# A change to a kernel

A Trainium2 kernel in raw Bass. Each change is traced through the code before it is run; then its result is given, and at the end why.

## The inputs

From the reference program:

~~~python
kernel_name = 'mk_early_fusion_embed_d1_tok_img512_r4_fb93b4'
~~~

The reference program's inputs, by name, type and shape:

~~~text
x: float32 [16, 1, 128, 128]
x_txt: int32 [16, 77]
mask_BS_f1_0: float32 [16, 77]
L0_tok_W1_w: float32 [128, 256]
L0_tok_W1_b: float32 [128]
L0_tok_W1_sw: float32 [128, 256]
L0_tok_W1_sb: float32 [128]
L0_tok_W2_w: float32 [128, 256]
L0_tok_W2_b: float32 [128]
L0_tok_W2_sw: float32 [128, 256]
L0_tok_W2_sb: float32 [128]
L0_tok_W3_w: float32 [128, 128]
L0_tok_W3_b: float32 [128]
L0_tok_eps_in1: float32 [256]
L0_tok_eps_out1: float32 [128]
L0_tok_eps_in2: float32 [256]
L0_tok_eps_out2: float32 [128]
L0_txt_item_emb: float32 [100001, 128]
L0_txt_pos_emb: float32 [200, 128]
L0_txt_Wq: float32 [4, 128, 128]
L0_txt_bq: float32 [4, 128]
L0_txt_Wk: float32 [4, 128, 128]
L0_txt_bk: float32 [4, 128]
L0_txt_Wv: float32 [4, 128, 128]
L0_txt_bv: float32 [4, 128]
L0_txt_Wo: float32 [4, 128, 128]
L0_txt_bo: float32 [4, 128]
L0_txt_ln1_g: float32 [4, 128]
L0_txt_ln1_b: float32 [4, 128]
L0_txt_ln2_g: float32 [4, 128]
L0_txt_ln2_b: float32 [4, 128]
L0_txt_W1: float32 [4, 128, 512]
L0_txt_b1: float32 [4, 512]
L0_txt_W2: float32 [4, 512, 128]
L0_txt_b2: float32 [4, 128]
L0_txt_lnf_g: float32 [128]
L0_txt_lnf_b: float32 [128]
L0_attn_w_qkv: float32 [384, 128]
L0_attn_b_qkv: float32 [384]
L0_attn_w_u: float32 [128, 128]
L0_attn_b_u: float32 [128]
L0_attn_w_out: float32 [128, 128]
L0_attn_b_out: float32 [128]
L0_ffn_gate_w: float32 [16, 128]
L0_ffn_expert_bias: float32 [16]
L0_ffn_shared_gate_up: float32 [256, 128]
L0_ffn_shared_down: float32 [128, 128]
L0_ffn_expert_gate_up: float32 [16, 256, 128]
L0_ffn_expert_down: float32 [16, 128, 128]
~~~

## The kernel

This version passes the check below. Parts that the changes do not touch are left out, as marked.

~~~python
from contextlib import ExitStack
import numpy as np
import concourse.bass as bass
from concourse import mybir
F32 = mybir.dt.float32
BF16 = mybir.dt.bfloat16
I32 = mybir.dt.int32
U32 = mybir.dt.uint32
ALU = mybir.AluOpType
ACT = mybir.ActivationFunctionType
AX = mybir.AxisListType
P = 128
D = 128
B = 16
NH, HD = 8, 16
VW = HD + 1
LAYERS = 4
S_IMG, S_TXT = 64, 77
S_ALL = S_IMG + S_TXT
K_JOINT = S_ALL // 2 + 1
IMG_TILES = B * S_IMG // P
TXT_TOKENS = B * S_TXT
TXT_TILES = -(-TXT_TOKENS // P)
TILES = IMG_TILES + TXT_TILES
LAST_ROWS = TXT_TOKENS - (TXT_TILES - 1) * P
COLS = TILES * P
T0 = IMG_TILES * P
FF = 4
E = 16
CHUNK_TILES = 3
CHUNK = CHUNK_TILES * P
CHUNKS = TILES // CHUNK_TILES
EPS = 1e-5
FAR = -1e30
Q_SCALE = 1.0 / np.sqrt(HD)
EXP_CAP = 30.0
def groups_of(first, count):
    return [(t, min(4, first + count - t)) for t in range(first, first + count, 4)]
TXT_GROUPS = groups_of(IMG_TILES, TXT_TILES)
ALL_GROUPS = groups_of(0, TILES)
NG = len(TXT_GROUPS)
NA = len(ALL_GROUPS)
C_ID, C_CAUSAL, C_JOINT, C_MASKL, C_HEAD, C_POS = 0, 128, 205, 276, 353, 361
C_IOTA = 489
C_ALL = 505
PAD_ROW = 96
V_G1, V_B1, V_BQ, V_BK, V_G2, V_B2, V_BF = 0, 1, 2, 3, 4, 5, 6
V_ALL = 10
R_BV, R_BO, R_B2 = 0, 128, 256
JV_BQ, JV_BK, JV_BU = 0, 1, 2
JR_BV, JR_BO, JR_W3B, JR_FG, JR_FB, JR_EB = 0, 128, 256, 384, 512, 640
JR_ALL = 656
# ... lines 53 to 57 left out
    def __init__(self, l):
        self.l = l
    def __call__(self, k):
        return self.l * B + k
    def group(self, g):
        return self.l * (B // 4) + g
# ... lines 64 to 70 left out
def build(nc, a, out):
    ctx = ExitStack()
    with ctx:
        def sb(name, shape, dt=F32):
            return ctx.enter_context(nc.sbuf_tensor(name, shape, dt))
        def sem(name):
            return ctx.enter_context(nc.semaphore(name))
        const = sb("const", [P, C_ALL])
        ident = const[:, C_ID:C_ID + P]
# ... lines 80 to 86 left out
        eps_t = sb("eps_t", [P, TILES])
        half_t = sb("half_t", [P, TILES])
        x_tok = sb("x_tok", [P, TILES, D])
        x_norm = sb("x_norm", [P, TILES, D])
        hT = sb("hT", [P, COLS])
        qT = sb("qT", [P, COLS])
        kT = sb("kT", [P, COLS])
        uT = sb("uT", [P, COLS])
        ctxT = sb("ctxT", [P, COLS])
# ... lines 96 to 98 left out
        veps = sb("veps", [P, TILES])
        rstd = sb("rstd", [P, TILES])
        k_exp = sb("k_exp", [P, 2, NH * S_TXT])
        v_txt = sb("v_txt", [P, B, NH, VW])
        v_joint = sb("v_joint", [P, B, NH, VW])
        probs = sb("probs", [P, 2, 2, 4 * S_TXT])
        probsT = sb("probsT", [P, 2, 2, 4 * S_TXT])
        pad_in = probsT[:].rearrange("p a b k -> p (a b k)")
        neg_max = sb("neg_max", [P, 2, NH], BF16)
        r_den = sb("r_den", [P, NH])
        ctx_sb_t = sb("ctx_sb_t", [P, 2, D])
        gelu_t = sb("gelu_t", [P, 2, FF, 512])
        w_qkv_t = sb("w_qkv_t", [P, 3 * D])
        w_o_t = sb("w_o_t", [P, D])
        w_1_t = sb("w_1_t", [P, FF * D])
        w_2_t = sb("w_2_t", [P, FF, D])
        vec = sb("vec", [P, V_ALL])
        row = sb("row", [P, 3 * D])
        jw = sb("jw", [P, 5 * D])
        jvec = sb("jvec", [P, 3])
        jrow = sb("jrow", [P, JR_ALL])
        idx = sb("idx", [P, TXT_TILES], I32)
        patches = sb("patches", [P, 2, T0])
        tok_w = sb("tok_w", [P, 2, 2, D])
        tok_sw = sb("tok_sw", [P, 2, 2, D])
        tok_w3 = sb("tok_w3", [P, D])
        tok_b = sb("tok_b", [P, 4])
        noise = sb("noise", [P, 6 + 2 * D])
        noise_abs = sb("noise_abs", [P, 6 + 2 * D])
        noise_root = sb("noise_root", [P, 6 + 2 * D])
        noise_sign = sb("noise_sign", [P, 6 + 2 * D])
        tok_bn = sb("tok_bn", [P, 2])
        pos_b = sb("pos_b", [P, D])
        w_gu = sb("w_gu", [P, E + 1, 2 * D])
        w_dn = sb("w_dn", [P, E + 1, D])
        w_gate = sb("w_gate", [P, E])
        select = sb("select", [P, E, P])
        aff = sb("aff", [P, TILES, E])
        route = sb("route", [P, TILES, E])
        route2 = sb("route2", [P, TILES, E])
        route3 = sb("route3", [P, TILES, E])
        top8 = sb("top8", [P, TILES, 8])
        place = sb("place", [P, TILES, 8], U32)
        gsum = sb("gsum", [P, TILES])
        gateT = sb("gateT", [P, COLS])
        slots = qT[:].rearrange("p (k s t) -> p k s t", k=3, s=2)
        silu_t, su_t, hg_t = slots[:, 0], slots[:, 1], slots[:, 2]
        oT_t = sb("oT_t", [P, CHUNK])
        ps = ctx.enter_context(nc.psum_tensor("ps", [P, 8, 512], F32))
        s_const = sem("s_const")
        s_tokin = sem("s_tokin")
        s_txtin = sem("s_txtin")
        s_pos = sem("s_pos")
        s_gather = sem("s_gather")
        s_joint = sem("s_joint")
        s_moe = sem("s_moe")
        s_wqkv, s_wo, s_w1, s_w2 = sem("s_wqkv"), sem("s_wo"), sem("s_w1"), sem("s_w2")
        s_vec, s_row = sem("s_vec"), sem("s_row")
        s_zero = sem("s_zero")
# ... lines 158 to 175 left out
        hT_sb = sem("hT_sb")
# ... lines 177 to 179 left out
        bias_added = sem("bias_added")
# ... lines 181 to 194 left out
        w2_psum = sem("w2_psum")
# ... lines 196 to 200 left out
        gates_sb = sem("gates_sb")
        gT_psum = sem("gT_psum")
        gT_sb = sem("gT_sb")
        g_psum, up_psum, gb_psum = sem("g_psum"), sem("up_psum"), sem("gb_psum")
        silu_sb = sem("silu_sb")
        su_sb = sem("su_sb")
        hg_sb = sem("hg_sb")
        d_psum = sem("d_psum")
        oT_sb = sem("oT_sb")
        oT_psum = sem("oT_psum")
        final_sb = sem("final_sb")
# ... lines 212 to 218 left out
        def joint_units():
            units = []
            for b in range(B):
                keys = kview(b % 2, K_JOINT)
                units.append(Unit(S_IMG, S_IMG, b * S_IMG, keys, v_joint[:, b], ident_bf[0:S_IMG, :],
                                  txt_mask[0:S_IMG, 0, 0:S_IMG], (b % 2) * S_IMG, b))
                units.append(Unit(S_TXT, K_JOINT, T0 + b * S_TXT, keys, v_joint[:, b], ident_bf[0:S_TXT, :],
                                  joint_mask[0:S_TXT, :], 2 * S_IMG + (b % 2) * S_TXT, b))
            return units
# ... lines 228 to 230 left out
        def attend_pe(pe, units, at, kexp_at):
            n = len(units)
            for i in range(n + 3):
# ... lines 234 to 286 left out
                if 0 <= i - 3 < n:
# ... lines 288 to 290 left out
                        pe.wait_ge(ctxT_sb, at.group(j // 4))
                    nc.tensor.transpose(ps[:, 7, u.c_off:u.c_off + u.nq], ctx_sb_t[0:u.nq, j % 2, :],
                                        ident[0:u.nq, 0:u.nq]).then_inc(c_psum, 1)
        def attend_act(act, units, at, evict_ctx):
            n = len(units)
            for i in range(n + 3):
                if 0 <= i - 1 < n:
                    u, j = units[i - 1], i - 1
                    act.wait_ge(pTb_psum, at(j + 1))
                    if j >= 2:
                        act.wait_ge(o_psum, at(j - 1))
                    nc.scalar.activation(probsT[0:u.nk, j % 2, 1, 0:4 * u.nq], ps[0:u.nk, 5, 0:4 * u.nq],
                                         ACT.Copy).then_inc(pTb_sb, 1)
                if i < n:
                    u = units[i]
                    act.wait_ge(shifted_psum, at(i + 1))
                    if i >= 2:
                        act.wait_ge(pTb_psum, at(i - 1))
                    nc.scalar.activation(probs[0:u.nq, i % 2, :, 0:4 * u.nk], scores_at(i, u),
                                         ACT.Exp).then_inc(probs_sb, 1)
                if 0 <= i - 3 < n and (i - 3) % 4 == 3:
                    act.wait_ge(c_psum, at(i - 2))
                    evict_ctx((i - 3) // 4)
        def attend_dve(dve, units, at):
            n = len(units)
            for i in range(n + 2):
                if i < n:
# ... lines 318 to 367 left out
        def norm_pool(pool, groups, at):
            for k, (t0, nt) in enumerate(groups):
                s = slice(t0, t0 + nt)
                pool.wait_ge(ln_mv, at(k + 1))
                nc.gpsimd.tensor_tensor(veps[:, s], mv[:, s, 1], eps_t[:, s], ALU.add).then_inc(ln_eps, 1)
                pool.wait_ge(ln_eps, at(k + 1))
                nc.gpsimd.tensor_tensor(rstd[:, s], veps[:, s], half_t[:, s], ALU.pow).then_inc(ln_rstd, 1)
        def norm_pe(pe, groups, xn_at, banks):
            for k, (t0, nt) in enumerate(groups):
                pe.wait_ge(xn_ready, xn_at(k + 1))
                for t in range(t0, t0 + nt):
                    last = nc.tensor.transpose(ps[:, banks[k], (t - t0) * P:(t - t0 + 1) * P],
                                               x_norm[:, t, :], ident)
                last.then_inc(xT_psum, 1)
        def project_tokens(weights, src, t0, nt, b):
            for t in range(t0, t0 + nt):
                last = nc.tensor.matmul(ps[:, b, (t - t0) * P:(t - t0 + 1) * P], src[:, t * P:(t + 1) * P],
                                        weights, start=True, stop=True)
            return last
        def row_of(r, n, rows=P):
            return r[0:rows].unsqueeze(1).broadcast_to([rows, n, r.shape[1]])
        block = ctx.enter_context(nc.Block())
        @block.sync
        def _(sp):
            sp.dma_start(const[:], a["const"]).then_inc(s_const, 16)
            sp.dma_start(idx[:, 0:TXT_TILES - 1],
                         a["tokens"]).then_inc(s_txtin, 16)
            sp.dma_start(idx[0:LAST_ROWS, TXT_TILES - 1:TXT_TILES],
                         a["tokens_end"]).then_inc(s_txtin, 16)
            sp.dma_start(noise[:, 0:6], a["noise_cols"]).then_inc(s_tokin, 16)
            sp.dma_start(noise[:, 6:6 + 2 * D], a["noise_rows"].broadcast_to([P, 2 * D])).then_inc(s_tokin, 16)
            sp.dma_start(tok_w[:].rearrange("p m c o -> p (m c o)"), a["tok_w"]).then_inc(s_tokin, 16)
            sp.dma_start(tok_sw[:].rearrange("p m c o -> p (m c o)"), a["tok_sw"]).then_inc(s_tokin, 16)
            sp.dma_start(tok_w3[:], a["tok_w3"]).then_inc(s_tokin, 16)
            sp.dma_start(tok_b[:], a["tok_b"]).then_inc(s_tokin, 16)
            sp.dma_start(patches[:].rearrange("p c t -> p (c t)"), a["patches"]).then_inc(s_tokin, 16)
            sp.dma_start(jrow[:], a["jrow"].broadcast_to([P, JR_ALL])).then_inc(s_joint, 16)
            sp.dma_start(pad_in[PAD_ROW:PAD_ROW + 1, :], a["pad_row"]).then_inc(s_txtin, 16)
            sp.dma_start(pad_col[0:S_TXT, :], a["pad_col"]).then_inc(s_txtin, 16)
            n9 = (TXT_TILES - 1) * P
            sp.dma_start(x_norm[:, IMG_TILES:TILES - 1, :],
                         a["pos"][0:n9, :].rearrange("(t p) d -> p t d", p=P)).then_inc(s_pos, 16)
            sp.dma_start(x_norm[0:LAST_ROWS, TILES - 1, :], a["pos"][n9:TXT_TOKENS, :]).then_inc(s_pos, 16)
            sp.dma_start(w_qkv_t[:], a["w_qkv"][0:P, :]).then_inc(s_wqkv, 16)
            sp.dma_start(vec[:], a["vec"][0:P, :]).then_inc(s_vec, 16)
            sp.dma_start(row[:], a["row"][0:1, :].broadcast_to([P, 3 * D])).then_inc(s_row, 16)
            sp.dma_start(w_o_t[:], a["w_o"][0:P, :]).then_inc(s_wo, 16)
            sp.dma_start(w_1_t[:], a["w_1"][0:P, :]).then_inc(s_w1, 16)
            sp.dma_start(w_2_t[:].rearrange("p f d -> p (f d)"), a["w_2"][0:P, :]).then_inc(s_w2, 16)
            with sp.Fori(1, LAYERS) as l:
                lo = l * P
                sp.wait_ge(v_psum, l * 4)
                sp.dma_start(w_qkv_t[:], a["w_qkv"][bass.ds(lo, P), :]).then_inc(s_wqkv, 16)
                sp.wait_ge(wo_psum, l * NG)
                sp.dma_start(w_o_t[:], a["w_o"][bass.ds(lo, P), :]).then_inc(s_wo, 16)
                sp.wait_ge(w1_psum, l * (NG * FF))
                sp.dma_start(w_1_t[:], a["w_1"][bass.ds(lo, P), :]).then_inc(s_w1, 16)
                sp.wait_ge(gelu_sb, l * (NG * FF))
                sp.dma_start(vec[:], a["vec"][bass.ds(lo, P), :]).then_inc(s_vec, 16)
                sp.wait_ge(bias_added, l * 2)
                sp.dma_start(row[:], a["row"][bass.ds(l, 1), :].broadcast_to([P, 3 * D])).then_inc(s_row, 16)
                sp.wait_ge(w2_psum, l * NG)
                sp.dma_start(w_2_t[:].rearrange("p f d -> p (f d)"), a["w_2"][bass.ds(lo, P), :]
                             ).then_inc(s_w2, 16)
            with sp.Fori(0, CHUNKS) as c:
                sp.wait_ge(final_sb, c + 2)
                sp.dma_start(out[bass.ds(c * CHUNK, CHUNK), :].rearrange("(t p) d -> p t d", p=P),
                             x_tok[:, bass.ds(c * CHUNK_TILES, CHUNK_TILES), :]).then_inc(s_out, 16)
            sp.wait_ge(s_out, 16 * CHUNKS)
        @block.gpsimd
        def _(pool):
            nc.gpsimd.memset(x_tok[:, TILES - 1, :], 0.0).then_inc(s_zero, 1)
            nc.gpsimd.memset(ctxT[:, T0 + TXT_TOKENS:COLS], 0.0).then_inc(s_zero, 1)
            nc.gpsimd.memset(eps_t[:], EPS).then_inc(s_zero, 1)
            nc.gpsimd.memset(half_t[:], -0.5).then_inc(s_zero, 1)
            nc.gpsimd.memset(v_joint[:], 1.0).then_inc(s_zero, 1)
            nc.gpsimd.memset(gateT[:], 0.0).then_inc(s_zero, 1)
            pool.wait_ge(s_txtin, 64)
            pool.wait_ge(s_zero, 6)
            for t in range(TXT_TILES):
                rows = P if t < TXT_TILES - 1 else LAST_ROWS
                pool.indirect_dma_start(
                    out=x_tok[0:rows, IMG_TILES + t, :], out_offset=None, in_=a["item_emb"],
                    in_offset=bass.IndirectOffsetOnAxis(ap=idx[0:rows, t:t + 1], axis=0)
                ).then_inc(s_gather, 16)
            pool.wait_ge(s_const, 16)
            with pool.Fori(0, LAYERS) as l:
                norm_pool(pool, TXT_GROUPS, lambda k: l * (2 * NG) + k)
                for b in range(B):
# ... lines 457 to 475 left out
            for b in range(B):
# ... lines 477 to 481 left out
                if b == 3:
                    pool.wait_ge(xn_ready, base + NG + NA)
                    pool.wait_ge(s_joint, 48)
                    nc.gpsimd.tensor_tensor(x_tok[:], x_tok[:], row_of(jrow[:, JR_BO:JR_BO + D], TILES),
                                            ALU.add).then_inc(bias_added, 1)
            norm_pool(pool, ALL_GROUPS, lambda k: base + NG + NA + k)
        @block.scalar
        def _(act):
            act.dma_start(jw[:], a["jw"]).then_inc(s_joint, 16)
            act.dma_start(jvec[:], a["jvec"]).then_inc(s_joint, 16)
            act.dma_start(w_gu[:].rearrange("p e f -> p (e f)"), a["w_gu"]).then_inc(s_moe, 16)
            act.dma_start(w_dn[:].rearrange("p e f -> p (e f)"), a["w_dn"]).then_inc(s_moe, 16)
            act.dma_start(w_gate[:], a["w_gate"]).then_inc(s_moe, 16)
            act.wait_ge(s_tokin, 16 * 7)
            nc.scalar.activation(noise_abs[:], noise[:], ACT.Abs).then_inc(s_act, 1)
            nc.scalar.activation(noise_sign[:], noise[:], ACT.Sign).then_inc(s_act, 1)
            act.wait_ge(s_act, 2)
            nc.scalar.activation(noise_root[:], noise_abs[:], ACT.Sqrt).then_inc(noise_ready, 1)
# ... lines 500 to 547 left out
                act.wait_ge(u_psum, g + 1)
                nc.scalar.activation(uT[:, t0 * P:(t0 + nt) * P], ps[:, 7, 0:nt * P], ACT.Identity,
                                     bias=jvec[:, JV_BU:JV_BU + 1]).then_inc(u_sb, 1)
            attend_act(act, joint_units(), lambda k: LAYERS * B + k, joint_ctx)
            act.wait_ge(ctxT_sb, LAYERS * 4 + 8)
            for g, (t0, nt) in enumerate(ALL_GROUPS):
                nc.scalar.activation(hT[:, t0 * P:(t0 + nt) * P], ctxT[:, t0 * P:(t0 + nt) * P],
                                     ACT.Silu).then_inc(silu_ctx, 1)
            norm_out(ALL_GROUPS, lambda k: base + NA + k, (0, 1, 2, 3, 4), None, None)
            act.wait_ge(lg_psum, 1)
            nc.scalar.activation(aff[:].rearrange("p t e -> p (t e)"), ps[:, 5, 0:TILES * E],
                                 ACT.Sigmoid).then_inc(aff_sb, 1)
            for g, (t0, nt) in enumerate(ALL_GROUPS):
                act.wait_ge(gT_psum, g + 1)
                nc.scalar.activation(gateT[0:E, t0 * P:(t0 + nt) * P], ps[0:E, (6, 7, 0, 1, 2)[g], 0:nt * P],
                                     ACT.Copy).then_inc(gT_sb, 1)
            n = E + 1
            with act.Fori(0, CHUNKS) as c:
                for e in range(n):
                    act.wait_ge(g_psum, c * n + (e + 1))
                    if e >= 2:
                        act.wait_ge(su_sb, c * n + (e - 1))
                    nc.scalar.activation(silu_t[:, e % 2, :], ps[:, e % 2, 0:CHUNK],
                                         ACT.Silu).then_inc(silu_sb, 1)
                act.wait_ge(d_psum, c * n + n)
                nc.scalar.activation(oT_t[:], ps[:, 6, 0:CHUNK], ACT.Copy).then_inc(oT_sb, 1)
        @block.tensor
        def _(pe):
            pe.wait_ge(tokw_ready, 1)
# ... lines 577 to 676 left out
                pe.wait_ge(gated_sb, g + 1)
                project_tokens(jw[:, 4 * D:5 * D], uT, t0, nt, 3 + g).then_inc(wo_psum, 1)
            norm_pe(pe, ALL_GROUPS, lambda k: base + NG + NA + k, (0, 1, 2, 3, 4))
            pe.wait_ge(s_moe, 48)
            pe.wait_ge(hT_sb, base + 2 * NA)
            for t in range(TILES):
                last = nc.tensor.matmul(ps[:, 5, t * E:(t + 1) * E], hT[:, t * P:(t + 1) * P], w_gate[:],
                                        start=True, stop=True)
            last.then_inc(lg_psum, 1)
            pe.wait_ge(gates_sb, 1)
            for g, (t0, nt) in enumerate(ALL_GROUPS):
                for t in range(t0, t0 + nt):
                    last = nc.tensor.transpose(ps[0:E, (6, 7, 0, 1, 2)[g], (t - t0) * P:(t - t0 + 1) * P],
                                               aff[:, t, :], ident)
                last.then_inc(gT_psum, 1)
            pe.wait_ge(gT_sb, NA)
            n = E + 1
            with pe.Fori(0, CHUNKS) as c:
                tok = bass.ds(c * CHUNK, CHUNK)
                def down(e):
                    if e < E:
                        pe.wait_ge(hg_sb, c * E + (e + 1))
                    else:
                        pe.wait_ge(su_sb, c * n + n)
                    nc.tensor.matmul(ps[:, 6, 0:CHUNK], w_dn[:, e, :], hg_t[:, e % 2, :],
                                     start=(e == 0), stop=(e == E)).then_inc(d_psum, 1)
                for e in range(n):
                    if e >= 2:
                        pe.wait_ge(silu_sb, c * n + (e - 1))
                    nc.tensor.matmul(ps[:, e % 2, 0:CHUNK], w_gu[:, e, 0:D], hT[:, tok],
                                     start=True, stop=True).then_inc(g_psum, 1)
                    if e >= 2:
                        pe.wait_ge(su_sb, c * n + (e - 1))
                    nc.tensor.matmul(ps[:, 2 + e % 2, 0:CHUNK], w_gu[:, e, D:2 * D], hT[:, tok],
                                     start=True, stop=True).then_inc(up_psum, 1)
                    if e < E:
                        if e >= 2:
                            pe.wait_ge(hg_sb, c * E + (e - 1))
                        nc.tensor.matmul(ps[:, 4 + e % 2, 0:CHUNK], select[:, e, :], gateT[:, tok],
                                         start=True, stop=True).then_inc(gb_psum, 1)
                    if e >= 1:
                        down(e - 1)
                down(E)
                pe.wait_ge(final_sb, c + 1)
                pe.wait_ge(oT_sb, c + 1)
                for t in range(CHUNK_TILES):
                    last = nc.tensor.transpose(ps[:, 7, t * P:(t + 1) * P], oT_t[:, t * P:(t + 1) * P], ident)
                last.then_inc(oT_psum, 1)
        @block.vector
        def _(dve):
            chain = [0]
            def link(ins):
                chain[0] += 1
                ins.then_inc(s_dve, 1)
                dve.wait_ge(s_dve, chain[0])
            dve.wait_ge(s_const, 16)
            dve.wait_ge(s_txtin, 64)
            nc.vector.tensor_copy(ident_bf[:], ident)
            nc.vector.tensor_copy(mask_l_bf[:], const[:, C_MASKL:C_MASKL + S_TXT])
            nc.vector.tensor_copy(joint_mask[:], const[:, C_JOINT:C_JOINT + K_JOINT])
# ... lines 737 to 742 left out
            nc.vector.tensor_scalar(
                v_txt[0:S_TXT, :, :, HD], pad_col1[0:S_TXT, :].unsqueeze(2).broadcast_to([S_TXT, B, NH]),
                1.0, None, ALU.add)
            nc.vector.tensor_copy(select[:], ident[:, 0:E].unsqueeze(2).broadcast_to([P, E, P])
                                  ).then_inc(s_masks, 1)
            dve.wait_ge(noise_ready, 1)
            dve.wait_ge(s_tokin, 16 * 7)
# ... lines 750 to 868 left out
            link(nc.vector.tensor_reduce(gsum[:], aff[:], AX.X, ALU.add))
            link(nc.vector.tensor_scalar(gsum[:], gsum[:], 1e-9, None, ALU.add))
            link(nc.vector.reciprocal(veps[:], gsum[:]))
            nc.vector.tensor_tensor(aff[:], aff[:], veps[:].unsqueeze(2).broadcast_to([P, TILES, E]),
                                    ALU.mult).then_inc(gates_sb, 1)
            nc.vector.memset(wait_carrier[:], 0.0).then_inc(final_sb, 1)
            n = E + 1
            with dve.Fori(0, CHUNKS) as c:
                def silu_up(e):
                    if e == E:
                        dve.wait_ge(d_psum, c * n + (e - 1))
                    dve.wait_ge(up_psum, c * n + (e + 1))
                    dve.wait_ge(silu_sb, c * n + (e + 1))
                    dst = hg_t if e == E else su_t
                    return nc.vector.tensor_tensor(dst[:, e % 2, :], silu_t[:, e % 2, :],
                                                   ps[:, 2 + e % 2, 0:CHUNK], ALU.mult)
                silu_up(0).then_inc(su_sb, 1)
                for e in range(E):
                    if e + 1 < E:
                        silu_up(e + 1).then_inc(su_sb, 1)
                    if e >= 2:
                        dve.wait_ge(d_psum, c * n + (e - 1))
                    dve.wait_ge(gb_psum, c * E + (e + 1))
                    dve.wait_ge(su_sb, c * n + (e + 1))
                    nc.vector.tensor_tensor(hg_t[:, e % 2, :], su_t[:, e % 2, :], ps[:, 4 + e % 2, 0:CHUNK],
                                            ALU.mult).then_inc(hg_sb, 1)
                silu_up(E).then_inc(su_sb, 1)
                dve.wait_ge(oT_psum, c + 1)
                xs = x_tok[:, bass.ds(c * CHUNK_TILES, CHUNK_TILES), :]
                nc.vector.tensor_tensor(xs, xs, ps[:, 7, 0:CHUNK].rearrange("p (t d) -> p t d", t=CHUNK_TILES),
                                        ALU.add).then_inc(final_sb, 1)
_NAMES = ["const", "tokens", "tokens_end", "noise_cols", "noise_rows", "tok_w", "tok_sw", "tok_w3", "tok_b", "patches",
          "pad_row", "pad_col", "pos", "item_emb", "w_qkv", "w_o", "w_1", "w_2", "vec", "row", "jw", "jvec",
          "jrow", "w_gu", "w_dn", "w_gate"]
def constants():
    c = np.zeros((P, C_ALL), np.float32)
    c[:, C_ID:C_ID + P] = np.eye(P)
# ... lines 906 to 917 left out
    c[:, C_POS:C_POS + D] = np.tile(pe, (P // S_IMG, 1))
    return c
def kernel(**inputs):
# ... lines 921 to 923 left out
    def t(name):
        return f[name]
# ... lines 926 to 930 left out
    tokens = t("x_txt").reshape(TXT_TOKENS)
    layers = range(LAYERS)
    arrays = {
# ... lines 934 to 957 left out
        "jvec": np.stack([t("L0_attn_b_qkv")[0:D], t("L0_attn_b_qkv")[D:2 * D], t("L0_attn_b_u")], axis=1),
        "jrow": np.concatenate([t("L0_attn_b_qkv")[2 * D:], t("L0_attn_b_out"), t("L0_tok_W3_b"), t("L0_txt_lnf_g"),
                                t("L0_txt_lnf_b"), t("L0_ffn_expert_bias")])[None, :],
        "w_gu": np.concatenate([t("L0_ffn_expert_gate_up").transpose(2, 0, 1),
                                t("L0_ffn_shared_gate_up").T[:, None, :]], axis=1).reshape(P, (E + 1) * 2 * D),
        "w_dn": np.concatenate([t("L0_ffn_expert_down").transpose(2, 0, 1),
                                t("L0_ffn_shared_down").T[:, None, :]], axis=1).reshape(P, (E + 1) * D),
        "w_gate": t("L0_ffn_gate_w").T,
    }
    nc = _bacc.Bacc("TRN2", target_bir_lowering=False, num_devices=1)
    given, aps = {}, {}
    for name in _NAMES:
        v = np.ascontiguousarray(arrays[name])
        given["in_" + name] = v
        aps[name] = nc.dram_tensor("in_" + name, v.shape, mybir.dt.from_np(v.dtype), kind="ExternalInput").ap()
    out = nc.dram_tensor("out_tokens", (COLS, D), F32, kind="ExternalOutput").ap()
# ... lines 974 to 977 left out
~~~

## The check

Each version is built for the chip and then run in the instruction-level simulator with its race detector on. The run must end, and the outputs must be finite and agree with the reference within bounds. A version can fail by a data race, a semaphore race, a deadlock, NaN or inf, wrong values, a read of memory that it has not written, or a refusal by the build. The simulator fills memory that was never written with NaN and refuses most reads of bytes that still belong to an earlier tile.

## Change 1, to the kernel above

~~~diff
--- before.py
+++ after.py
@@ -3,6 +3,7 @@
 import concourse.bass as bass
 from concourse import mybir
 F32 = mybir.dt.float32
+F32R = mybir.dt.float32r
 BF16 = mybir.dt.bfloat16
 I32 = mybir.dt.int32
 U32 = mybir.dt.uint32
@@ -30,6 +31,8 @@
 CHUNK_TILES = 3
 CHUNK = CHUNK_TILES * P
 CHUNKS = TILES // CHUNK_TILES
+EW = 3 * D
+STAGE = 4
 EPS = 1e-5
 FAR = -1e30
 Q_SCALE = 1.0 / np.sqrt(HD)
@@ -99,7 +102,6 @@
         veps = sb("veps", [P, TILES])
         rstd = sb("rstd", [P, TILES])
         k_exp = sb("k_exp", [P, 2, NH * S_TXT])
-        v_txt = sb("v_txt", [P, B, NH, VW])
         v_joint = sb("v_joint", [P, B, NH, VW])
         probs = sb("probs", [P, 2, 2, 4 * S_TXT])
         probsT = sb("probsT", [P, 2, 2, 4 * S_TXT])
@@ -107,51 +109,69 @@
         neg_max = sb("neg_max", [P, 2, NH], BF16)
         r_den = sb("r_den", [P, NH])
         ctx_sb_t = sb("ctx_sb_t", [P, 2, D])
-        gelu_t = sb("gelu_t", [P, 2, FF, 512])
-        w_qkv_t = sb("w_qkv_t", [P, 3 * D])
-        w_o_t = sb("w_o_t", [P, D])
-        w_1_t = sb("w_1_t", [P, FF * D])
-        w_2_t = sb("w_2_t", [P, FF, D])
-        vec = sb("vec", [P, V_ALL])
-        row = sb("row", [P, 3 * D])
         jw = sb("jw", [P, 5 * D])
         jvec = sb("jvec", [P, 3])
         jrow = sb("jrow", [P, JR_ALL])
         idx = sb("idx", [P, TXT_TILES], I32)
-        patches = sb("patches", [P, 2, T0])
-        tok_w = sb("tok_w", [P, 2, 2, D])
-        tok_sw = sb("tok_sw", [P, 2, 2, D])
-        tok_w3 = sb("tok_w3", [P, D])
-        tok_b = sb("tok_b", [P, 4])
-        noise = sb("noise", [P, 6 + 2 * D])
-        noise_abs = sb("noise_abs", [P, 6 + 2 * D])
-        noise_root = sb("noise_root", [P, 6 + 2 * D])
-        noise_sign = sb("noise_sign", [P, 6 + 2 * D])
-        tok_bn = sb("tok_bn", [P, 2])
-        pos_b = sb("pos_b", [P, D])
-        w_gu = sb("w_gu", [P, E + 1, 2 * D])
-        w_dn = sb("w_dn", [P, E + 1, D])
         w_gate = sb("w_gate", [P, E])
-        select = sb("select", [P, E, P])
-        aff = sb("aff", [P, TILES, E])
-        route = sb("route", [P, TILES, E])
-        route2 = sb("route2", [P, TILES, E])
-        route3 = sb("route3", [P, TILES, E])
+        select = sb("select", [P, E, P], F32R)
+        gateT = sb("gateT", [P, COLS], F32R)
         top8 = sb("top8", [P, TILES, 8])
         place = sb("place", [P, TILES, 8], U32)
         gsum = sb("gsum", [P, TILES])
-        gateT = sb("gateT", [P, COLS])
+        oT_t = sb("oT_t", [P, CHUNK])
         slots = qT[:].rearrange("p (k s t) -> p k s t", k=3, s=2)
         silu_t, su_t, hg_t = slots[:, 0], slots[:, 1], slots[:, 2]
-        oT_t = sb("oT_t", [P, CHUNK])
+        def after_keys(k):
+            n = TILES * E
+            return kT[:, k * n:(k + 1) * n].rearrange("p (t e) -> p t e", t=TILES)
+        aff, route, route2, route3 = (after_keys(k) for k in range(4))
+        with ExitStack() as early:
+            def sbe(name, shape, dt=F32):
+                return early.enter_context(nc.sbuf_tensor(name, shape, dt))
+            v_txt = sbe("v_txt", [P, B, NH, VW])
+            gelu_t = sbe("gelu_t", [P, 2, FF, 512])
+            w_qkv_t = sbe("w_qkv_t", [P, 3 * D])
+            w_o_t = sbe("w_o_t", [P, D])
+            w_1_t = sbe("w_1_t", [P, FF * D])
+            w_2_t = sbe("w_2_t", [P, FF, D])
+            vec = sbe("vec", [P, V_ALL])
+            row = sbe("row", [P, 3 * D])
+            patches = sbe("patches", [P, 2, T0])
+            tok_w = sbe("tok_w", [P, 2, 2, D])
+            tok_sw = sbe("tok_sw", [P, 2, 2, D])
+            tok_w3 = sbe("tok_w3", [P, D])
+            tok_b = sbe("tok_b", [P, 4])
+            noise = sbe("noise", [P, 6 + 2 * D])
+            noise_abs = sbe("noise_abs", [P, 6 + 2 * D])
+            noise_root = sbe("noise_root", [P, 6 + 2 * D])
+            noise_sign = sbe("noise_sign", [P, 6 + 2 * D])
+            tok_bn = sbe("tok_bn", [P, 2])
+            pos_b = sbe("pos_b", [P, D])
+        w_stage = sb("w_stage", [P, STAGE, EW])
+        w_hi = sb("w_hi", [P, E + 1, EW], F32R)
+        w_lo = sb("w_lo", [P, E + 1, EW], F32R)
+        h_hi = sb("h_hi", [P, COLS], F32R)
+        h_lo = sb("h_lo", [P, COLS], F32R)
+        hg_hi = sb("hg_hi", [P, 2, CHUNK], F32R)
+        hg_lo = sb("hg_lo", [P, 2, CHUNK], F32R)
+        gates = sb("gates", [P, TILES, 2 * E], F32R)
         ps = ctx.enter_context(nc.psum_tensor("ps", [P, 8, 512], F32))
         s_const = sem("s_const")
         s_tokin = sem("s_tokin")
+        s_idx = sem("s_idx")
         s_txtin = sem("s_txtin")
         s_pos = sem("s_pos")
         s_gather = sem("s_gather")
         s_joint = sem("s_joint")
-        s_moe = sem("s_moe")
+        s_gate = sem("s_gate")
+        s_expert = [sem(f"s_expert{k}") for k in range(STAGE)]
+        whi_sb = sem("whi_sb")
+        wlo_sb = sem("wlo_sb")
+        hhi_sb = sem("hhi_sb")
+        hlo_sb = sem("hlo_sb")
+        hghi_sb = sem("hghi_sb")
+        hglo_sb = sem("hglo_sb")
         s_wqkv, s_wo, s_w1, s_w2 = sem("s_wqkv"), sem("s_wo"), sem("s_w1"), sem("s_w2")
         s_vec, s_row = sem("s_vec"), sem("s_row")
         s_zero = sem("s_zero")
@@ -291,7 +311,7 @@
                         pe.wait_ge(ctxT_sb, at.group(j // 4))
                     nc.tensor.transpose(ps[:, 7, u.c_off:u.c_off + u.nq], ctx_sb_t[0:u.nq, j % 2, :],
                                         ident[0:u.nq, 0:u.nq]).then_inc(c_psum, 1)
-        def attend_act(act, units, at, evict_ctx):
+        def attend_act(act, units, at, evict_ctx, beside=lambda i: None):
             n = len(units)
             for i in range(n + 3):
                 if 0 <= i - 1 < n:
@@ -311,6 +331,7 @@
                 if 0 <= i - 3 < n and (i - 3) % 4 == 3:
                     act.wait_ge(c_psum, at(i - 2))
                     evict_ctx((i - 3) // 4)
+                beside(i)
         def attend_dve(dve, units, at):
             n = len(units)
             for i in range(n + 2):
@@ -391,9 +412,9 @@
         def _(sp):
             sp.dma_start(const[:], a["const"]).then_inc(s_const, 16)
             sp.dma_start(idx[:, 0:TXT_TILES - 1],
-                         a["tokens"]).then_inc(s_txtin, 16)
+                         a["tokens"]).then_inc(s_idx, 16)
             sp.dma_start(idx[0:LAST_ROWS, TXT_TILES - 1:TXT_TILES],
-                         a["tokens_end"]).then_inc(s_txtin, 16)
+                         a["tokens_end"]).then_inc(s_idx, 16)
             sp.dma_start(noise[:, 0:6], a["noise_cols"]).then_inc(s_tokin, 16)
             sp.dma_start(noise[:, 6:6 + 2 * D], a["noise_rows"].broadcast_to([P, 2 * D])).then_inc(s_tokin, 16)
             sp.dma_start(tok_w[:].rearrange("p m c o -> p (m c o)"), a["tok_w"]).then_inc(s_tokin, 16)
@@ -429,6 +450,14 @@
                 sp.wait_ge(w2_psum, l * NG)
                 sp.dma_start(w_2_t[:].rearrange("p f d -> p (f d)"), a["w_2"][bass.ds(lo, P), :]
                              ).then_inc(s_w2, 16)
+            sp.wait_ge(w2_psum, LAYERS * NG)
+            sp.wait_ge(bias_added, LAYERS * 2)
+            for e in range(E + 1):
+                if e >= STAGE:
+                    sp.wait_ge(wlo_sb, e - STAGE + 1)
+                    sp.wait_ge(whi_sb, e - STAGE + 1)
+                sp.dma_start(w_stage[:, e % STAGE, :], a["w_exp"][e * P:(e + 1) * P, :]
+                             ).then_inc(s_expert[e % STAGE], 16)
             with sp.Fori(0, CHUNKS) as c:
                 sp.wait_ge(final_sb, c + 2)
                 sp.dma_start(out[bass.ds(c * CHUNK, CHUNK), :].rearrange("(t p) d -> p t d", p=P),
@@ -437,19 +466,20 @@
         @block.gpsimd
         def _(pool):
             nc.gpsimd.memset(x_tok[:, TILES - 1, :], 0.0).then_inc(s_zero, 1)
-            nc.gpsimd.memset(ctxT[:, T0 + TXT_TOKENS:COLS], 0.0).then_inc(s_zero, 1)
-            nc.gpsimd.memset(eps_t[:], EPS).then_inc(s_zero, 1)
-            nc.gpsimd.memset(half_t[:], -0.5).then_inc(s_zero, 1)
-            nc.gpsimd.memset(v_joint[:], 1.0).then_inc(s_zero, 1)
-            nc.gpsimd.memset(gateT[:], 0.0).then_inc(s_zero, 1)
-            pool.wait_ge(s_txtin, 64)
-            pool.wait_ge(s_zero, 6)
+            pool.wait_ge(s_idx, 32)
+            pool.wait_ge(s_zero, 1)
             for t in range(TXT_TILES):
                 rows = P if t < TXT_TILES - 1 else LAST_ROWS
                 pool.indirect_dma_start(
                     out=x_tok[0:rows, IMG_TILES + t, :], out_offset=None, in_=a["item_emb"],
                     in_offset=bass.IndirectOffsetOnAxis(ap=idx[0:rows, t:t + 1], axis=0)
                 ).then_inc(s_gather, 16)
+            nc.gpsimd.memset(ctxT[:, T0 + TXT_TOKENS:COLS], 0.0).then_inc(s_zero, 1)
+            nc.gpsimd.memset(eps_t[:], EPS).then_inc(s_zero, 1)
+            nc.gpsimd.memset(half_t[:], -0.5).then_inc(s_zero, 1)
+            nc.gpsimd.memset(v_joint[:], 1.0).then_inc(s_zero, 1)
+            nc.gpsimd.memset(gateT[:].bitcast(F32), 0.0).then_inc(s_zero, 1)
+            pool.wait_ge(s_zero, 6)
             pool.wait_ge(s_const, 16)
             with pool.Fori(0, LAYERS) as l:
                 norm_pool(pool, TXT_GROUPS, lambda k: l * (2 * NG) + k)
@@ -484,14 +514,29 @@
                     pool.wait_ge(s_joint, 48)
                     nc.gpsimd.tensor_tensor(x_tok[:], x_tok[:], row_of(jrow[:, JR_BO:JR_BO + D], TILES),
                                             ALU.add).then_inc(bias_added, 1)
+                for e in range(max(b - 2, 0), b - 1 if b < B - 1 else E + 1):
+                    pool.wait_ge(whi_sb, e + 1)
+                    nc.gpsimd.tensor_tensor(w_lo[:, e, :], w_stage[:, e % STAGE, :], w_hi[:, e, :].bitcast(F32),
+                                            ALU.subtract).then_inc(wlo_sb, 1)
             norm_pool(pool, ALL_GROUPS, lambda k: base + NG + NA + k)
+            for g, (t0, nt) in enumerate(ALL_GROUPS):
+                s = slice(t0 * P, (t0 + nt) * P)
+                pool.wait_ge(hhi_sb, g + 1)
+                nc.gpsimd.tensor_tensor(h_lo[:, s], hT[:, s], h_hi[:, s].bitcast(F32),
+                                        ALU.subtract).then_inc(hlo_sb, 1)
+            n = 2 * (E + 1)
+            with pool.Fori(0, CHUNKS // 2) as c:
+                for p in range(n):
+                    pool.wait_ge(hghi_sb, c * n + (p + 1))
+                    if p >= 2:
+                        pool.wait_ge(d_psum, c * n + (p - 1))
+                    nc.gpsimd.tensor_tensor(hg_lo[:, p % 2, :], hg_t[:, p % 2, :], hg_hi[:, p % 2, :].bitcast(F32),
+                                            ALU.subtract).then_inc(hglo_sb, 1)
         @block.scalar
         def _(act):
             act.dma_start(jw[:], a["jw"]).then_inc(s_joint, 16)
             act.dma_start(jvec[:], a["jvec"]).then_inc(s_joint, 16)
-            act.dma_start(w_gu[:].rearrange("p e f -> p (e f)"), a["w_gu"]).then_inc(s_moe, 16)
-            act.dma_start(w_dn[:].rearrange("p e f -> p (e f)"), a["w_dn"]).then_inc(s_moe, 16)
-            act.dma_start(w_gate[:], a["w_gate"]).then_inc(s_moe, 16)
+            act.dma_start(w_gate[:], a["w_gate"]).then_inc(s_gate, 16)
             act.wait_ge(s_tokin, 16 * 7)
             nc.scalar.activation(noise_abs[:], noise[:], ACT.Abs).then_inc(s_act, 1)
             nc.scalar.activation(noise_sign[:], noise[:], ACT.Sign).then_inc(s_act, 1)
@@ -548,29 +593,49 @@
                 act.wait_ge(u_psum, g + 1)
                 nc.scalar.activation(uT[:, t0 * P:(t0 + nt) * P], ps[:, 7, 0:nt * P], ACT.Identity,
                                      bias=jvec[:, JV_BU:JV_BU + 1]).then_inc(u_sb, 1)
-            attend_act(act, joint_units(), lambda k: LAYERS * B + k, joint_ctx)
+            def split_weights(i):
+                if i >= 2 and i % 2 == 0:
+                    e = i // 2 - 1
+                    act.wait_ge(s_expert[e % STAGE], 16 * (e // STAGE + 1))
+                    nc.scalar.activation(w_hi[:, e, :], w_stage[:, e % STAGE, :], ACT.Copy).then_inc(whi_sb, 1)
+            attend_act(act, joint_units(), lambda k: LAYERS * B + k, joint_ctx, split_weights)
             act.wait_ge(ctxT_sb, LAYERS * 4 + 8)
             for g, (t0, nt) in enumerate(ALL_GROUPS):
                 nc.scalar.activation(hT[:, t0 * P:(t0 + nt) * P], ctxT[:, t0 * P:(t0 + nt) * P],
                                      ACT.Silu).then_inc(silu_ctx, 1)
             norm_out(ALL_GROUPS, lambda k: base + NA + k, (0, 1, 2, 3, 4), None, None)
+            for g, (t0, nt) in enumerate(ALL_GROUPS):
+                s = slice(t0 * P, (t0 + nt) * P)
+                act.wait_ge(hT_sb, base + NA + g + 1)
+                nc.scalar.activation(h_hi[:, s], hT[:, s], ACT.Copy).then_inc(hhi_sb, 1)
             act.wait_ge(lg_psum, 1)
-            nc.scalar.activation(aff[:].rearrange("p t e -> p (t e)"), ps[:, 5, 0:TILES * E],
+            nc.scalar.activation(kT[:, 0:TILES * E], ps[:, 5, 0:TILES * E],
                                  ACT.Sigmoid).then_inc(aff_sb, 1)
             for g, (t0, nt) in enumerate(ALL_GROUPS):
                 act.wait_ge(gT_psum, g + 1)
-                nc.scalar.activation(gateT[0:E, t0 * P:(t0 + nt) * P], ps[0:E, (6, 7, 0, 1, 2)[g], 0:nt * P],
+                nc.scalar.activation(gateT[0:2 * E, t0 * P:(t0 + nt) * P], ps[0:2 * E, (6, 7, 0, 1, 2)[g], 0:nt * P],
                                      ACT.Copy).then_inc(gT_sb, 1)
-            n = E + 1
-            with act.Fori(0, CHUNKS) as c:
-                for e in range(n):
-                    act.wait_ge(g_psum, c * n + (e + 1))
-                    if e >= 2:
-                        act.wait_ge(su_sb, c * n + (e - 1))
-                    nc.scalar.activation(silu_t[:, e % 2, :], ps[:, e % 2, 0:CHUNK],
-                                         ACT.Silu).then_inc(silu_sb, 1)
-                act.wait_ge(d_psum, c * n + n)
-                nc.scalar.activation(oT_t[:], ps[:, 6, 0:CHUNK], ACT.Copy).then_inc(oT_sb, 1)
+            n = 2 * (E + 1)
+            with act.Fori(0, CHUNKS // 2) as c:
+                for p in range(n + 4):
+                    if p < n:
+                        act.wait_ge(g_psum, c * n + (p + 1))
+                        if p >= 2:
+                            act.wait_ge(su_sb, c * n + (p - 1))
+                        nc.scalar.activation(silu_t[:, p % 2, :], ps[:, p % 2, 0:CHUNK],
+                                             ACT.Silu).then_inc(silu_sb, 1)
+                    if 0 <= p - 1 < n:
+                        j = p - 1
+                        act.wait_ge(hg_sb, c * n + (j + 1))
+                        if j >= 2:
+                            act.wait_ge(d_psum, c * n + (j - 1))
+                        nc.scalar.activation(hg_hi[:, j % 2, :], hg_t[:, j % 2, :], ACT.Copy).then_inc(hghi_sb, 1)
+                    if p >= 3 and (p - 3) % (E + 1) == E:
+                        k = (p - 3) // (E + 1)
+                        act.wait_ge(d_psum, c * n + (k + 1) * (E + 1))
+                        if k == 1:
+                            act.wait_ge(oT_psum, c * 2 + 1)
+                        nc.scalar.activation(oT_t[:], ps[:, 6 + k, 0:CHUNK], ACT.Copy).then_inc(oT_sb, 1)
         @block.tensor
         def _(pe):
             pe.wait_ge(tokw_ready, 1)
@@ -677,7 +742,7 @@
                 pe.wait_ge(gated_sb, g + 1)
                 project_tokens(jw[:, 4 * D:5 * D], uT, t0, nt, 3 + g).then_inc(wo_psum, 1)
             norm_pe(pe, ALL_GROUPS, lambda k: base + NG + NA + k, (0, 1, 2, 3, 4))
-            pe.wait_ge(s_moe, 48)
+            pe.wait_ge(s_gate, 16)
             pe.wait_ge(hT_sb, base + 2 * NA)
             for t in range(TILES):
                 last = nc.tensor.matmul(ps[:, 5, t * E:(t + 1) * E], hT[:, t * P:(t + 1) * P], w_gate[:],
@@ -686,42 +751,50 @@
             pe.wait_ge(gates_sb, 1)
             for g, (t0, nt) in enumerate(ALL_GROUPS):
                 for t in range(t0, t0 + nt):
-                    last = nc.tensor.transpose(ps[0:E, (6, 7, 0, 1, 2)[g], (t - t0) * P:(t - t0 + 1) * P],
-                                               aff[:, t, :], ident)
+                    last = nc.tensor.transpose(ps[0:2 * E, (6, 7, 0, 1, 2)[g], (t - t0) * P:(t - t0 + 1) * P],
+                                               gates[:, t, :].bitcast(F32), ident)
                 last.then_inc(gT_psum, 1)
             pe.wait_ge(gT_sb, NA)
-            n = E + 1
-            with pe.Fori(0, CHUNKS) as c:
-                tok = bass.ds(c * CHUNK, CHUNK)
-                def down(e):
-                    if e < E:
-                        pe.wait_ge(hg_sb, c * E + (e + 1))
-                    else:
-                        pe.wait_ge(su_sb, c * n + n)
-                    nc.tensor.matmul(ps[:, 6, 0:CHUNK], w_dn[:, e, :], hg_t[:, e % 2, :],
-                                     start=(e == 0), stop=(e == E)).then_inc(d_psum, 1)
-                for e in range(n):
-                    if e >= 2:
-                        pe.wait_ge(silu_sb, c * n + (e - 1))
-                    nc.tensor.matmul(ps[:, e % 2, 0:CHUNK], w_gu[:, e, 0:D], hT[:, tok],
-                                     start=True, stop=True).then_inc(g_psum, 1)
-                    if e >= 2:
-                        pe.wait_ge(su_sb, c * n + (e - 1))
-                    nc.tensor.matmul(ps[:, 2 + e % 2, 0:CHUNK], w_gu[:, e, D:2 * D], hT[:, tok],
-                                     start=True, stop=True).then_inc(up_psum, 1)
-                    if e < E:
-                        if e >= 2:
-                            pe.wait_ge(hg_sb, c * E + (e - 1))
-                        nc.tensor.matmul(ps[:, 4 + e % 2, 0:CHUNK], select[:, e, :], gateT[:, tok],
-                                         start=True, stop=True).then_inc(gb_psum, 1)
-                    if e >= 1:
-                        down(e - 1)
-                down(E)
-                pe.wait_ge(final_sb, c + 1)
-                pe.wait_ge(oT_sb, c + 1)
-                for t in range(CHUNK_TILES):
-                    last = nc.tensor.transpose(ps[:, 7, t * P:(t + 1) * P], oT_t[:, t * P:(t + 1) * P], ident)
-                last.then_inc(oT_psum, 1)
+            pe.wait_ge(hlo_sb, NA)
+            pe.wait_ge(wlo_sb, E + 1)
+            n = 2 * (E + 1)
+            def split_product(dst, w, e, x_hi, x_lo, start=True, stop=True):
+                nc.tensor.matmul(dst, w_lo[:, e, w * D:(w + 1) * D], x_hi, start=start, stop=False)
+                nc.tensor.matmul(dst, w_hi[:, e, w * D:(w + 1) * D], x_hi, start=False, stop=False)
+                return nc.tensor.matmul(dst, w_hi[:, e, w * D:(w + 1) * D], x_lo, start=False, stop=stop)
+            with pe.Fori(0, CHUNKS // 2) as c:
+                for p in range(n + 4):
+                    k, e = divmod(p, E + 1)
+                    if p < n:
+                        tok = bass.ds(c * (2 * CHUNK) + k * CHUNK, CHUNK)
+                        if p >= 2:
+                            pe.wait_ge(silu_sb, c * n + (p - 1))
+                        split_product(ps[:, p % 2, 0:CHUNK], 0, e, h_hi[:, tok], h_lo[:, tok]
+                                      ).then_inc(g_psum, 1)
+                        if p >= 2:
+                            pe.wait_ge(su_sb, c * n + (p - 1))
+                        split_product(ps[:, 2 + p % 2, 0:CHUNK], 1, e, h_hi[:, tok], h_lo[:, tok]
+                                      ).then_inc(up_psum, 1)
+                        if e < E:
+                            if p >= 2:
+                                pe.wait_ge(hg_sb, c * n + (p - 1))
+                            nc.tensor.matmul(ps[:, 4 + p % 2, 0:CHUNK], select[:, e, :], gateT[:, tok],
+                                             start=True, stop=True).then_inc(gb_psum, 1)
+                    if 0 <= p - 2 < n:
+                        j = p - 2
+                        kj, ej = divmod(j, E + 1)
+                        pe.wait_ge(hglo_sb, c * n + (j + 1))
+                        if ej == 0 and kj == 0:
+                            pe.wait_ge(final_sb, c * 2 + 1)
+                        split_product(ps[:, 6 + kj, 0:CHUNK], 2, ej, hg_hi[:, j % 2, :], hg_lo[:, j % 2, :],
+                                      start=(ej == 0), stop=(ej == E)).then_inc(d_psum, 1)
+                    if p >= 4 and (p - 4) % (E + 1) == E:
+                        kj = (p - 4) // (E + 1)
+                        pe.wait_ge(oT_sb, c * 2 + (kj + 1))
+                        for t in range(CHUNK_TILES):
+                            last = nc.tensor.transpose(ps[:, 6 + kj, t * P:(t + 1) * P],
+                                                       oT_t[:, t * P:(t + 1) * P], ident)
+                        last.then_inc(oT_psum, 1)
         @block.vector
         def _(dve):
             chain = [0]
@@ -730,7 +803,7 @@
                 ins.then_inc(s_dve, 1)
                 dve.wait_ge(s_dve, chain[0])
             dve.wait_ge(s_const, 16)
-            dve.wait_ge(s_txtin, 64)
+            dve.wait_ge(s_txtin, 32)
             nc.vector.tensor_copy(ident_bf[:], ident)
             nc.vector.tensor_copy(mask_l_bf[:], const[:, C_MASKL:C_MASKL + S_TXT])
             nc.vector.tensor_copy(joint_mask[:], const[:, C_JOINT:C_JOINT + K_JOINT])
@@ -743,7 +816,8 @@
             nc.vector.tensor_scalar(
                 v_txt[0:S_TXT, :, :, HD], pad_col1[0:S_TXT, :].unsqueeze(2).broadcast_to([S_TXT, B, NH]),
                 1.0, None, ALU.add)
-            nc.vector.tensor_copy(select[:], ident[:, 0:E].unsqueeze(2).broadcast_to([P, E, P])
+            link(nc.vector.tensor_tensor(gsum[:, 0:E], ident[:, 0:E], ident[:, E:2 * E], ALU.add))
+            nc.vector.tensor_copy(select[:], gsum[:, 0:E].unsqueeze(2).broadcast_to([P, E, P])
                                   ).then_inc(s_masks, 1)
             dve.wait_ge(noise_ready, 1)
             dve.wait_ge(s_tokin, 16 * 7)
@@ -869,37 +943,43 @@
             link(nc.vector.tensor_reduce(gsum[:], aff[:], AX.X, ALU.add))
             link(nc.vector.tensor_scalar(gsum[:], gsum[:], 1e-9, None, ALU.add))
             link(nc.vector.reciprocal(veps[:], gsum[:]))
-            nc.vector.tensor_tensor(aff[:], aff[:], veps[:].unsqueeze(2).broadcast_to([P, TILES, E]),
-                                    ALU.mult).then_inc(gates_sb, 1)
+            link(nc.vector.tensor_tensor(aff[:], aff[:], veps[:].unsqueeze(2).broadcast_to([P, TILES, E]), ALU.mult))
+            link(nc.vector.tensor_copy(gates[:, :, 0:E], aff[:]))
+            nc.vector.tensor_tensor(gates[:, :, E:2 * E], aff[:], gates[:, :, 0:E].bitcast(F32),
+                                    ALU.subtract).then_inc(gates_sb, 1)
             nc.vector.memset(wait_carrier[:], 0.0).then_inc(final_sb, 1)
-            n = E + 1
-            with dve.Fori(0, CHUNKS) as c:
-                def silu_up(e):
-                    if e == E:
-                        dve.wait_ge(d_psum, c * n + (e - 1))
-                    dve.wait_ge(up_psum, c * n + (e + 1))
-                    dve.wait_ge(silu_sb, c * n + (e + 1))
-                    dst = hg_t if e == E else su_t
-                    return nc.vector.tensor_tensor(dst[:, e % 2, :], silu_t[:, e % 2, :],
-                                                   ps[:, 2 + e % 2, 0:CHUNK], ALU.mult)
-                silu_up(0).then_inc(su_sb, 1)
-                for e in range(E):
-                    if e + 1 < E:
-                        silu_up(e + 1).then_inc(su_sb, 1)
-                    if e >= 2:
-                        dve.wait_ge(d_psum, c * n + (e - 1))
-                    dve.wait_ge(gb_psum, c * E + (e + 1))
-                    dve.wait_ge(su_sb, c * n + (e + 1))
-                    nc.vector.tensor_tensor(hg_t[:, e % 2, :], su_t[:, e % 2, :], ps[:, 4 + e % 2, 0:CHUNK],
-                                            ALU.mult).then_inc(hg_sb, 1)
-                silu_up(E).then_inc(su_sb, 1)
-                dve.wait_ge(oT_psum, c + 1)
-                xs = x_tok[:, bass.ds(c * CHUNK_TILES, CHUNK_TILES), :]
-                nc.vector.tensor_tensor(xs, xs, ps[:, 7, 0:CHUNK].rearrange("p (t d) -> p t d", t=CHUNK_TILES),
-                                        ALU.add).then_inc(final_sb, 1)
+            n = 2 * (E + 1)
+            with dve.Fori(0, CHUNKS // 2) as c:
+                for p in range(n + 4):
+                    if p < n:
+                        dve.wait_ge(up_psum, c * n + (p + 1))
+                        dve.wait_ge(silu_sb, c * n + (p + 1))
+                        shared = p % (E + 1) == E
+                        if shared:
+                            dve.wait_ge(hglo_sb, c * n + (p - 1))
+                        ins = nc.vector.tensor_tensor((hg_t if shared else su_t)[:, p % 2, :], silu_t[:, p % 2, :],
+                                                      ps[:, 2 + p % 2, 0:CHUNK], ALU.mult)
+                        ins.then_inc(su_sb, 1)
+                        if shared:
+                            dve.wait_ge(su_sb, c * n + (p + 1))
+                            nc.vector.memset(wait_carrier[:], 0.0).then_inc(hg_sb, 1)
+                        else:
+                            dve.wait_ge(gb_psum, c * (2 * E) + (p - p // (E + 1) + 1))
+                            dve.wait_ge(su_sb, c * n + (p + 1))
+                            if p >= 2:
+                                dve.wait_ge(hglo_sb, c * n + (p - 1))
+                            nc.vector.tensor_tensor(hg_t[:, p % 2, :], su_t[:, p % 2, :],
+                                                    ps[:, 4 + p % 2, 0:CHUNK], ALU.mult).then_inc(hg_sb, 1)
+                    if p >= 4 and (p - 4) % (E + 1) == E:
+                        k = (p - 4) // (E + 1)
+                        dve.wait_ge(oT_psum, c * 2 + (k + 1))
+                        xs = x_tok[:, bass.ds(c * (2 * CHUNK_TILES) + k * CHUNK_TILES, CHUNK_TILES), :]
+                        nc.vector.tensor_tensor(
+                            xs, xs, ps[:, 6 + k, 0:CHUNK].rearrange("p (t d) -> p t d", t=CHUNK_TILES),
+                            ALU.add).then_inc(final_sb, 1)
 _NAMES = ["const", "tokens", "tokens_end", "noise_cols", "noise_rows", "tok_w", "tok_sw", "tok_w3", "tok_b", "patches",
           "pad_row", "pad_col", "pos", "item_emb", "w_qkv", "w_o", "w_1", "w_2", "vec", "row", "jw", "jvec",
-          "jrow", "w_gu", "w_dn", "w_gate"]
+          "jrow", "w_exp", "w_gate"]
 def constants():
     c = np.zeros((P, C_ALL), np.float32)
     c[:, C_ID:C_ID + P] = np.eye(P)
@@ -958,10 +1038,11 @@
         "jvec": np.stack([t("L0_attn_b_qkv")[0:D], t("L0_attn_b_qkv")[D:2 * D], t("L0_attn_b_u")], axis=1),
         "jrow": np.concatenate([t("L0_attn_b_qkv")[2 * D:], t("L0_attn_b_out"), t("L0_tok_W3_b"), t("L0_txt_lnf_g"),
                                 t("L0_txt_lnf_b"), t("L0_ffn_expert_bias")])[None, :],
-        "w_gu": np.concatenate([t("L0_ffn_expert_gate_up").transpose(2, 0, 1),
-                                t("L0_ffn_shared_gate_up").T[:, None, :]], axis=1).reshape(P, (E + 1) * 2 * D),
-        "w_dn": np.concatenate([t("L0_ffn_expert_down").transpose(2, 0, 1),
-                                t("L0_ffn_shared_down").T[:, None, :]], axis=1).reshape(P, (E + 1) * D),
+        "w_exp": np.concatenate([
+            np.concatenate([t("L0_ffn_expert_gate_up").transpose(0, 2, 1), t("L0_ffn_expert_down").transpose(0, 2, 1)],
+                           axis=2),
+            np.concatenate([t("L0_ffn_shared_gate_up").T, t("L0_ffn_shared_down").T], axis=1)[None]],
+            axis=0).reshape((E + 1) * P, EW),
         "w_gate": t("L0_ffn_gate_w").T,
     }
     nc = _bacc.Bacc("TRN2", target_bir_lowering=False, num_devices=1)
~~~

### Trace

1. Hunks in order.
- Names F32R, EW=384 and STAGE=4.
- SBUF: v_txt and the early weights move into a stack `early` that closes before w_stage, w_hi, w_lo, h_hi, h_lo, hg_hi, hg_lo and gates are allocated. aff and the three route buffers become views of kT. select and gateT become F32R.
- Semaphores: s_idx, s_gate, s_expert[0..3] and six split semaphores are added.
- attend_act gets a `beside` hook.
- SP: index loads count on s_idx, and 17 expert loads go into 4 stage slots.
- Pool: gathers move ahead of five memsets. w_lo, h_lo and hg_lo subtractions are added.
- ACT: split copies, and a skewed expert loop.
- PE: three-term products, two chunks per trip, banks 0-7.
- DVE: select from two identities, hi/lo gates, a new loop.
- Host: w_exp replaces w_gu and w_dn.

2. Does the space fit? TILES=18 and COLS=2304. The early set totals 8704+16384+1536+512+2048+2048+40+1536+8192+2048+2048+512+16+4192+8+512 = 50336 bytes. The late set is 6144+26112·2+9216·2+3072·2+2304 = 85248. The printed permanent buffers come to about 116864, so the peak is about 202112, against about 197920 before. The usable space is about 208 KiB, about 212,800 bytes. The hidden masks and statistics would have to exceed 10 KiB to break this. They are left out, but the growth is only 4192 bytes.

3. Is anything overwritten early through the overlay? w_stage covers bytes 0-6144 of the early region, all v_txt. w_hi covers 6144-32256: the rest of v_txt, gelu_t, the layer weights, vec and part of row. w_lo covers 32256-58368: the end of row, patches, token weights, noise and pos_b. SP first waits `sp.wait_ge(w2_psum, LAYERS * NG)` and `sp.wait_ge(bias_added, LAYERS * 2)`. PE's last w_2 product follows its v_txt, w_qkv, w_o and w_1 reads, and matmuls complete in order. gelu_t is consumed by w2, and bias_added covers the row tail. ACT writes w_hi only after an s_expert wait, so it inherits this. w_lo is written from b=2 on, behind whi_sb, during joint attention. The image embedding lines are left out, but their result must be in x_tok before the joint norm that feeds this attention. No exposed read is visible.

4. Stage ring. Load e reuses slot e%4 after `wlo_sb` and `whi_sb` reach e-3. ACT waits 16·(e//4+1) on that slot's own semaphore. For e=4, slot 0 reaches 32 only after split 0 was consumed, so no two in-flight DMAs share a counter. This also respects the Trainium skill's DMA page: one semaphore per in-flight slot.

5. Do the split hooks deadlock attention? There are 32 units, so i runs 0..34. Even i from 2 gives e=0..16, all 17. Pool runs e=0 at b=2, e=b-2 up to b=14, then 13..16 at b=15. At b=2 Pool wants whi_sb 1, given at ACT i=2 after units 0..2, whose keys belong to batches 0 and 1, already spread. In general e=b-2 comes at i=2b-2, a unit of batch b-1. ACT at i=10 needs expert 4, hence wlo 1 from b=2. At i=34 it needs wlo 13 (e=12), made at b=14. At b=15 the keys precede the splits in the body. The bodies of spread_keys and attend_pe are left out; the printed dependencies form no cycle.

6. Gather reordering. Pool waits s_idx 32 and s_zero 1, which is the x_tok tail memset, before the gathers. The other memsets finish before `pool.wait_ge(s_zero, 6)`, which precedes norm_pool. Users of ctxT padding and v_joint come after rstd, so the order passes through ln_rstd. s_txtin now has two increments, pad_row and pad_col, and DVE waits 32. A hidden wait for 64 would hang, but the diff shows no such line left unadjusted.

7. kT and qT reuse. aff uses 288 columns per view, four views 1152 of 2304. ACT writes it after lg_psum, which follows the joint attention that consumed kT. The slots use 3·2·384 = 2304 columns of qT exactly. Both are late enough.

8. Gates. `select` is built from ident[:, 0:E]+ident[:, E:2E], with a linked gsum, so column block e picks partitions e and e+16. gates holds hi in 0:16 and lo in 16:32, and the transpose fills ps[0:32]. gateT partitions 32-127 are zeroed by Pool, so select·gateT gives hi+lo and no NaN. The memset writes through `.bitcast(F32)`. Whether the build wants an F32R producer for those zeros is not stated; zero is exactly representable either way.

9. h split. ACT waits `hT_sb, base + NA + g + 1`, which agrees with PE's final base+2·NA. Pool waits hhi_sb g+1. PE waits hlo_sb 5 and wlo_sb 17, which imply both hi halves.

10. Expert loop counts: n=34, three trips. At p=0 and 1 PE waits for nothing in the trip. At p=18 PE waits silu_sb, su_sb and hg_sb at c·34+17, freeing banks 0, 2 and 4 from p=16. Down j=16 needs hglo_sb c·34+17. gb counts: p=15 waits 16, p=17 waits 17, p=32 waits 32, matching two sets of 16. Shared p=16 and p=33 increment hg_sb by the carrier after su_sb is awaited. All four streams advance 34.

11. Slot reuse. hg_t at DVE p waits hglo_sb p-1, so Pool has read p-2, and ACT before it. hg_hi and hg_lo wait d_psum for j-2. At the next trip's p=0 and 1, those waits are absent. Is the reuse open? DVE waits up_psum c·34+1, whose PE matmul follows down 33 of the former trip; that waited hglo, itself behind hg_sb 34. ACT's and Pool's writes come behind hg_sb and hghi_sb. Closed by PE order.

12. Output banks. Down of chunk k accumulates in bank 6+k. ACT evicts at p=19 after d_psum 17, given at PE p=18. PE p=20 waits oT_sb, transposes into the same bank, and DVE p=20 adds. ACT at p=19 needs g_psum 20, already issued at PE p=19, and hg_sb 19, from DVE p=18; neither needs the transposes. The second round is ACT p=36, PE and DVE p=37, with oT_t guarded by `oT_psum, c * 2 + 1`. The next trip's bank 6 waits final_sb c·2+1, which covers both chunks. Bank 7 at p=19 is behind that too. PE and DVE never share a bank here without a wait.

13. Progress. DVE p needs Pool p-2, which needs ACT's copy in its iteration p-1, which needs DVE p-2 and d_psum for j=p-4, issued at PE p-2. Each dependency points backwards. SP's store of chunk c waits final_sb c+2, matching six adds after the initial one.

14. Values. The products are w_lo·x_hi + w_hi·x_hi + w_hi·x_lo, with only the low-low term dropped. w_exp is [E,d,256] beside [E,d,128], with the shared block last, reshaped to 17·128 rows of 384: gate, up and down at w=0, 1, 2. start and stop follow the first and last matmul. Pool touches only SBUF.

15. Weighing. No fault follows from the printed lines. The riskiest access is the overlay of w_stage and w_hi on early buffers, closed by SP's two waits before the first expert load. What remains is hidden readers and builder rules for F32R. A pass is expected.

Verdict before the run: it passes the check (chance of passing: 80 in 100).

### Result

The version passed the check.

## Why change 1 passed

A near version deadlocked:

~~~text
DeadlockException: Deadlock detected!
simulate(): machine quiescent with 11 timeline(s) still parked — deadlock:
  Core 0: ACT waits for PE, PE waits for ACT.
  The program has branches, so an instruction said to be still to come may never run.
  Core 0: ACT is stuck at I-1400 (EventSemaphore, just before kernel.py:625): g_psum (Sem179) is 20 and must be >= 21. PE I-3557 (Matmult, kernel.py:764) adds 1 on each pass of its loop, and PE is stuck in that loop at I-3875; 33 more instructions would add to it.
[cut]
~~~

From that version to this one:

~~~diff
--- before.py
+++ after.py
@@ -618,5 +618,5 @@
             n = 2 * (E + 1)
             with act.Fori(0, CHUNKS // 2) as c:
-                for p in range(n + 5):
+                for p in range(n + 4):
                     if p < n:
                         act.wait_ge(g_psum, c * n + (p + 1))
@@ -631,6 +631,6 @@
                             act.wait_ge(d_psum, c * n + (j - 1))
                         nc.scalar.activation(hg_hi[:, j % 2, :], hg_t[:, j % 2, :], ACT.Copy).then_inc(hghi_sb, 1)
-                    if p >= 4 and (p - 4) % (E + 1) == E:
-                        k = (p - 4) // (E + 1)
+                    if p >= 3 and (p - 3) % (E + 1) == E:
+                        k = (p - 3) // (E + 1)
                         act.wait_ge(d_psum, c * n + (k + 1) * (E + 1))
                         if k == 1:
@@ -789,6 +789,6 @@
                         split_product(ps[:, 6 + kj, 0:CHUNK], 2, ej, hg_hi[:, j % 2, :], hg_lo[:, j % 2, :],
                                       start=(ej == 0), stop=(ej == E)).then_inc(d_psum, 1)
-                    if p >= 3 and (p - 3) % (E + 1) == E:
-                        kj = (p - 3) // (E + 1)
+                    if p >= 4 and (p - 4) % (E + 1) == E:
+                        kj = (p - 4) // (E + 1)
                         pe.wait_ge(oT_sb, c * 2 + (kj + 1))
                         for t in range(CHUNK_TILES):
@@ -971,6 +971,6 @@
                             nc.vector.tensor_tensor(hg_t[:, p % 2, :], su_t[:, p % 2, :],
                                                     ps[:, 4 + p % 2, 0:CHUNK], ALU.mult).then_inc(hg_sb, 1)
-                    if p >= 3 and (p - 3) % (E + 1) == E:
-                        k = (p - 3) // (E + 1)
+                    if p >= 4 and (p - 4) % (E + 1) == E:
+                        k = (p - 4) // (E + 1)
                         dve.wait_ge(oT_psum, c * 2 + (k + 1))
                         xs = x_tok[:, bass.ds(c * (2 * CHUNK_TILES) + k * CHUNK_TILES, CHUNK_TILES), :]
~~~

The easiest place to break was the handover of a finished chunk's sum from PE to ACT and back. ACT evicts it in its trip p=19 (`p >= 3 and (p - 3) % (E + 1) == E`). That trip needs `g_psum` 20, issued at PE's p=19, `su_sb` 18 from DVE's p=17, `hg_sb` 19 from DVE's p=18, and `d_psum` 17, issued at PE's p=18. PE asks for `oT_sb` only at p=20 (`p >= 4 and (p - 4) % (E + 1) == E`), after issuing gate product 21. Nothing ACT needs therefore lies behind PE's wait. The second chunk keeps this order at p=36 and p=37, where ACT waits only for `d_psum` and `oT_psum`.

The near version swapped the two offsets. PE waited for `oT_sb` at p=19, with 20 gate products issued, while ACT evicted only at p=20, whose first line waits for `g_psum` 21. The message shows this: "g_psum (Sem179) is 20 and must be >= 21". PE's own wait is cut off, but the message has PE waiting for ACT, and the code leaves only `pe.wait_ge(oT_sb, c * 2 + (kj + 1))`: the one other wait for ACT between gate products 20 and 21 is for `silu_sb` 19, which ACT gave at p=18.

The rule comes from the code and the message: each engine runs its stream in order, so a wait blocks every later increment on that engine.

On a chip. No chip run of this version is shown, and a pass in the simulator leaves that open.

The trace in hindsight. Step 12 decided it: it placed the eviction at ACT p=19 and the transposes at PE p=20, and found that ACT "needs g_psum 20, already issued at PE p=19". Step 13 covered the other backward dependencies. One detail of step 10 is false, without effect on the verdict: p=16 is the shared block and issues no `gb_psum` product, so bank 4 was last used at p=14, which the wait for `hg_sb` 17 also covers. Steps 3, 5 and 6 rested partly on left-out lines (the early readers, attend_pe, spread_keys, possible hidden waits), and step 2 on the hidden buffers. The result settles that the space fits and that the bitcast memset of gateT is accepted, and, in the simulator, that no hidden wait on s_txtin hangs.

To carry over. When a loop over several engines is skewed by hand, take each handover that returns to the first engine and check that the awaited trip needs no increment the waiting engine issues only after its wait.
